# A change to a kernel

A Trainium2 kernel in raw Bass. Each change is traced through the code before it is run; then its result is given, and at the end why.

## The inputs

From the reference program:

~~~python
kernel_name = 'mk_seq_postln_d2_jaxref_r2_342a64'
~~~

The reference program's inputs, by name, type and shape:

~~~text
L0_attn_x: float32 [8, 1024, 512]
L0_attn_Wq: float32 [512, 128]
L0_attn_bq: float32 [128]
L0_attn_Wk: float32 [512, 128]
L0_attn_bk: float32 [128]
L0_attn_Wv: float32 [512, 128]
L0_attn_bv: float32 [128]
L0_attn_Wa: float32 [512, 1]
L0_attn_ba: float32 [1]
L0_attn_Wb: float32 [512, 1]
L0_attn_bb: float32 [1]
L0_attn_Wg: float32 [512, 128]
L0_attn_bg: float32 [128]
L0_attn_Wo: float32 [128, 512]
L0_attn_bo: float32 [512]
L0_ffn_qweights: int32 [6, 512, 512]
L0_ffn_scales: float32 [6, 512, 32]
L0_ffn_biases: float32 [6, 512]
L0_ffn_lora_a: float32 [6, 32, 512]
L0_ffn_lora_b: float32 [6, 512, 32]
L0_ffn_ln_gamma: float32 [3, 512]
L0_ffn_ln_beta: float32 [3, 512]
L1_attn_Wq: float32 [512, 512]
L1_attn_Wkv: float32 [512, 128]
L1_attn_Wk: float32 [128, 512]
L1_attn_Wv: float32 [128, 0]
L1_attn_Wo: float32 [512, 512]
L1_attn_q_g: float32 [32]
L1_attn_k_g: float32 [32]
L1_ffn_U1: float32 [512, 128]
L1_ffn_V1: float32 [128, 2048]
L1_ffn_b1: float32 [2048]
L1_ffn_U2: float32 [2048, 128]
L1_ffn_V2: float32 [128, 512]
L1_ffn_b2: float32 [512]
~~~

## The kernel

This version passes the check below. Parts that the changes do not touch are left out, as marked.

~~~python
import math
from contextlib import ExitStack
import concourse.bass as bass
from concourse import mybir
F32 = mybir.dt.float32
F32R = mybir.dt.float32r
I32 = mybir.dt.int32
U8 = mybir.dt.uint8
ALU = mybir.AluOpType
ACT = mybir.ActivationFunctionType
P = 128
LN_EPS = 1e-5
LO_ROW = 32
def wait(eng, sem, value):
    if isinstance(value, int) and value <= 0:
        return
    eng.wait_ge(sem, value)
# ... lines 18 to 39 left out
class KeptInSbuf:
    def __init__(self, nc, w, shape):
        batches, _, dim = shape
# ... lines 43 to 65 left out
def delta_rule_and_weights(nc, x, w, consts, masks, x1, q, kept):
# ... lines 67 to 69 left out
    GB = 4
    GROUPS = batches // GB
    CHUNKS = steps // P
    LEVELS = P.bit_length() - 1
# ... lines 74 to 86 left out
    with nc.cleanup_on_exit(), ExitStack() as ctx:
# ... lines 88 to 101 left out
        both, kvab_tile = [P, 2, GB, P], [P, GB, KV]
        gate, khat, kvab, DT, A, qkA, qkT, XZ, S, x_in, x_res = ([None] * GROUPS for _ in range(11))
        gate[0], khat[0], kvab[0], DT[0], qkA[0] = lay(W_at[0], [
# ... lines 105 to 107 left out
        qkT[0], XZ[0], S[0], A[0], diag = lay(W_at[1], [
            ("qkT0", both, F32), ("XZ0", four_slots, F32), ("S0", [P, GB, 2, P], F32), ("A0", wide_tile, F32), ("diag", wide_tile, F32)], W_at[2])
        *L, MnT, M_both, Z_both, mask_both, zeros = lay(W_at[2], [(f"L{i}", [P, PAIRS, P], F32) for i in range(1, LEVELS)] + [
            ("MnT", wide_tile, F32), ("M_both", [P, PAIRS, P], F32), ("Z_both", [P, PAIRS, P], F32), ("mask_both", [P, LEVELS, P], F32), ("zeros", [P, P], F32)], W_at[3])
# ... lines 112 to 114 left out
        w_lo, xT_hi, xT_lo, A[1], DT[1], UT = lay(W_at[4], [
            ("w_lo", [P, KT, COLS], F32R), ("xT_hi", [P, GB, KT, P], F32R), ("xT_lo", [P, GB, KT, P], F32R), ("A1", wide_tile, F32), ("DT1", wide_tile, F32),
            ("UT", wide_tile, F32)], W_at[6])
        mask, wo_st, sq = lay(kept.b_all_at, [("mask", [P, LEVELS, P], I32), ("wo_st", [P, dim], F32), ("sq", [P, P], F32)], kept.x_in_at)
        gate[1], khat[1], kvab[1], PT, S[1] = lay(kept.x_in_at, [
            ("gate1", wide_tile, F32), ("khat1", wide_tile, F32), ("kvab1", kvab_tile, F32), ("PT", wide_tile, F32), ("S1", [P, GB, 2, P], F32)], kept.free_at)
        (w_st, x_in[0], x_in[1], w_hi, qkT[1], XZ[1], bR, wU, qkA[1], og, ogT_hi, ogT_lo, z, x_res[0], x_res[1], wo_hi, wo_lo,
         scale, ss, ss_floor, rn, ab, stats, mv, veps, rstd, minus_half, eps, b_qg, minus_mean, shift, nought) = lay(kept.free_at, [
            ("w_st", [P, KT, COLS], F32), ("x_in0", [P, GB, dim], F32), ("x_in1", [P, GB, dim], F32), ("w_hi", [P, KT, COLS], F32R),
            ("qkT1", both, F32), ("XZ1", four_slots, F32), ("bR", wide_tile, F32), ("wU", wide_tile, F32), ("qkA1", both, F32),
# ... lines 125 to 127 left out
            ("ss", column, F32), ("ss_floor", column, F32), ("rn", column, F32), ("ab", [P, GB, 2], F32),
            ("stats", [P, GB, 6], F32), ("mv", [P, GB, 2], F32), ("veps", column, F32), ("rstd", column, F32),
# ... lines 130 to 132 left out
        ident = ident4[:, 0, :]
        level_L, = lay(at_of["wo_st"], [("level_L", [P, PAIRS, P], F32)], at_of["sq"])
# ... lines 135 to 153 left out
        pair = [p[:, :].rearrange("p (s z n) -> p s z n", s=2, z=2) for p in p_pair]
        pair4 = [p[:, :].rearrange("p (s n) -> p s n", s=GB) for p in p_pair]
# ... lines 156 to 165 left out
        def inverse_T(g, s):
            return state(g, s // 2)[:, X_B if s % 2 else Z_A, :]
# ... lines 168 to 175 left out
        Y_ps_of = [p_wide[:, 0:P], p_tr[1][:, 0:P]]
        X_ps_of = [p[:, 0:P] for p in p_pair]
        last_ps_of = [p[:, 0:P].rearrange("p (y n) -> p y n", y=2) for p in p_pair]
        kT_halves = [p[:, 0:2 * P].rearrange("p (s n) -> p s n", s=2) for p in p_tr]
        decay_halves = [p[:, 0:2 * P].rearrange("p (s n) -> p s n", s=2) for p in (p_wide, p_pj[1])]
        p_q, p_g = p_pj
# ... lines 182 to 188 stand in the diff
        prep_names = """scale_in unit_done small_in b_all_in lb_in la_early_in la_late_in x_first lb_hi_done lb_lo_done la_hi_done la_lo_done lbT_ps lbT_done
            dequant_done rows_used wT_ps W_hi_done W_lo_done""".split()
        w_ = {n: sem(f"weights_{n}") for n in prep_names}
        q_in = [sem(f"weights_q_in{l}") for l in range(QLAYERS)]
        x_in_dma = [sem(f"x_in_dma{g}") for g in range(GROUPS)]
        x_res_dma = [sem(f"x_res_dma{g}") for g in range(GROUPS)]
# ... lines 195 to 199 left out
        def state_used(c):
            return not isinstance(c, int) or c < CHUNKS - 1
        def rows(dram, c, g):
            return dram[g * GB:(g + 1) * GB, bass.ds(c * P, P), :].rearrange("b p d -> p b d")
        def order(text):
            pieces = []
            for word in text.split():
                what, *i = word.rstrip("'").split(".")
                i = tuple(int(v) for v in i)
# ... lines 209 to 216 stand in the diff
            Y.2.0 T.2.0 Y.2.1 T.2.1 attn.0.2' X.2.0 X.2.1 z.0' attn.1.0'
            Y.3.0 T.3.0 Y.3.1 T.3.1 attn.1.1' X.3.0 X.3.1 stats.0' attn.1.2'
            Y.4.0 T.4.0 Y.4.1 T.4.1 attn.2.0' X.4.0 X.4.1 z.1' attn.2.1'
            Y.5.0 T.5.0 Y.5.1 T.5.1 attn.2.2' X.5.0 X.5.1 z.2' stats.1' attn.3.0'
            Y.6.0 T.6.0 Y.6.1 T.6.1 attn.3.1' attn.3.2' inverse.0 inverse.1 z.3'""")
        def dequants(*tiles):
# ... lines 223 to 228 left out
        ORDER_PREVIOUS = with_more({
            ("norm", 1, 2): [("unit", 0, 0)] + dequants((0, 0)),
            ("norm", 3, 2): dequants((0, 1)),
            ("kh", 0, 0): dequants((0, 2), (0, 3))})
        ORDER_LAST = with_more({
            ("norm", 1, 2): dequants((1, 0)),
            ("norm", 3, 2): dequants((1, 1)),
            ("kh", 0, 0): dequants((1, 2), (1, 3)),
            ("X", (1, 1), 0): dequants((2, 0)),
            ("X", (2, 0), 0): [("la_hi", 0, 0)],
            ("X", (2, 1), 0): dequants((2, 1)),
            ("X", (3, 0), 0): [("la_hi", 1, 0)],
            ("stats", 0, 1): [("la_lo", 0, 0), ("lb_hi", 0, 0), ("lb_hi", 1, 0)],
            ("X", (4, 0), 0): dequants((2, 2)) + [("lb_hi", 2, 0), ("lb_lo", 0, 0)],
            ("z", 1, 1): [("norm", 0, 1), ("la_lo", 1, 0), ("la_hi", 2, 0)],
            ("X", (5, 0), 0): dequants((2, 3)) + [("la_hi", 3, 0)],
            ("stats", 1, 1): dequants((3, 0)) + [("la_lo", 2, 0)],
            ("inverse", 0, 0): [("la_lo", 3, 0), ("norm", 1, 1), ("KS", 0, 0)]})
        def tail(text):
            units = ((CHUNKS - 1, 1), (CHUNKS - 1, 0))
            order = []
            for word in text.split():
                what, *i = word.rstrip("'").split(".")
                i = tuple(int(v) for v in i)
# ... lines 253 to 259 stand in the diff
            tile.4.0 dequant.5.0 low.4.0 tile.4.1 dequant.5.1 low.4.1 tile.4.2 dequant.5.2 low.4.2 tile.4.3 dequant.5.3 low.4.3
            tile.5.0 low.5.0 tile.5.1 low.5.1 tile.5.2 low.5.2 tile.5.3 low.5.3 whole_banks""")
        RING = [piece[:2] for piece in TAIL if piece[0] in ("lbT", "tile")]
        EARLY_PIECES = len([piece for piece in TAIL[:TAIL.index(("ogT", 0, (CHUNKS - 1, 1)))] if piece[0] in ("lbT", "tile")])
        EARLY_BANKS = (p_tr[0], p_tr[1], p_pj[0], p_pj[1])
        LATE_BANKS = (p_tr[0], p_tr[1], p_wide, p_pair[0])
        RING_BANK = [EARLY_BANKS[n % 4] if n < EARLY_PIECES else LATE_BANKS[(n - EARLY_PIECES) % 4] for n in range(len(RING))]
        def ring_bank(*piece):
            return RING_BANK[RING.index(piece)]
        def ring_read(eng, bank, pieces):
            for n in reversed(range(pieces)):
                if RING_BANK[n] is bank:
                    what, i = RING[n]
                    if what == "lbT":
# ... lines 274 to 278 left out
        def ring_free(eng, *piece):
            n = RING.index(piece)
            bank = RING_BANK[n]
            if not ring_read(eng, bank, n):
                if bank is p_wide:
                    eng.wait_ge(s_["PT_done"], GROUPS * CHUNKS)
                elif bank is p_pair[0]:
                    eng.wait_ge(s_["inverse_done"], 2 * GROUPS * CHUNKS)
# ... lines 287 to 290 left out
        def run(eng, pieces):
            def preparation(*rounds, order=ORDER):
                for what, i, behind in order:
                    if what in pieces and behind < len(rounds):
                        pieces[what](*rounds[behind], i)
            preparation((0, 0))
            preparation((0, 1), (0, 0))
            with eng.Fori(1, CHUNKS - 1) as c:
                preparation((c, 0), (c - 1, 1), (c - 1, 0))
                preparation((c, 1), (c, 0), (c - 1, 1))
            preparation((CHUNKS - 1, 0), (CHUNKS - 2, 1), (CHUNKS - 2, 0), order=ORDER_PREVIOUS)
            preparation((CHUNKS - 1, 1), (CHUNKS - 1, 0), (CHUNKS - 2, 1), order=ORDER_LAST)
            for what, i, unit in TAIL:
                if what in pieces:
                    pieces[what](*unit, i)
        @block.sync
        def _(sp):
# ... lines 308 to 319 left out
            def store(c, g):
                for s in range(GB):
                    wait(sp, s_["x1_done"], GB * (GROUPS * c + g) + s + 1)
                    sp.dma_start(rows(x1, c, g)[:, s, :], z[:, s, :]).then_inc(x1_out[s], 16)
            def load(c, g):
                wait(sp, s_["xT_ps"], GB * (GROUPS * c + g - 1))
# ... lines 326 to 357 left out
            sp.wait_ge(s_["inverse_ps"], 2 * GROUPS * CHUNKS)
            for i, l in enumerate(kept.BIAS_LAYERS):
                sp.dma_start(kept.b_all[:, i, :], q["biases"][l:l + 1, :].to_broadcast([P, dim])).then_inc(w_["b_all_in"], 16)
            sp.wait_ge(s_["PT_ps"], GROUPS * CHUNKS)
# ... lines 362 to 379 left out
        def _(pool):
# ... lines 381 to 389 left out
            def root(c, g, h):
# ... lines 391 to 394 left out
            def identity(c, g, h):
                n = GROUPS * c + g
                if h == 0:
                    if not isinstance(n, int) or n > 1:
                        wait_apart(pool, s_["Y_ps"], 2 * (LEVELS - 1) * (n - 1), (s_["filled"], FILLED))
                    for h in range(PAIRS):
                        nc.gpsimd.tensor_copy(state(g, h)[:, X_A:X_B + 1, :], ident4[:, 0:2, :]).then_inc(s_["x_ident"], 1)
            def diag_(c, g, h):
# ... lines 403 to 405 left out
                nc.gpsimd.tensor_tensor(diag[:, half, :], ident4[:, half, :], ab[:, half, 1:2].to_broadcast([P, 2, P]), ALU.mult).then_inc(s_["diag_done"], 1)
            def part(c, g, i):
                if i == 2:
                    pool.wait_ge(s_["M_both_done"], 2 * (GROUPS * c + g) + 2)
                nc.gpsimd.tensor_tensor(M_part[i][:, :, :], M_both[:, :, :], mask_both[:, i, :].unsqueeze(1).to_broadcast([P, PAIRS, P]),
                                        ALU.mult).then_inc(s_["M_part_done"], 1)
            def kA(c, g, _):
# ... lines 413 to 415 left out
                nc.gpsimd.tensor_tensor(qkA[g][:, 1, :, :], qkT[g][:, 1, :, :], A[g][:, :, :], ALU.mult).then_inc(s_["kA_done"], 1)
            def qA(c, g, _):
# ... lines 418 to 420 left out
                nc.gpsimd.tensor_tensor(qkA[g][:, 0, :, :], qkT[g][:, 0, :, :], A[g][:, :, :], ALU.mult).then_inc(s_["qA_done"], 1)
            def ogT(c, g, _):
# ... lines 423 to 434 left out
            def residual(s):
                def piece(c, g, _):
# ... lines 437 to 441 left out
            def lb_lo(c, g, _):
# ... lines 443 to 452 left out
            run(pool, {"KS": residual(0), "U": residual(1), "PT": residual(2), "S": residual(3), "xT": identity, "root": root, "diag": diag_, "part": part, "kA": kA, "qA": qA, "ogT": ogT, "stats": stats_,
                       "lb_lo": lb_lo, "la_lo": la_lo})
        @block.scalar
        def _(act):
# ... lines 457 to 471 left out
            nc.scalar.activation(w_hi[:, :, :], w_st[:, :, :], ACT.Copy).then_inc(s_["w_hi_done"], 1)
            nc.scalar.activation(wo_hi[:, :], wo_st[:, :], ACT.Copy).then_inc(s_["w_hi_done"], 1)
            act.wait_ge(s_["b_in"], B_IN)
            act.wait_ge(s_["bank_written"], 2)
            def seed(c, g, s):
                n = GROUPS * c + g
                if s < 2:
                    wait(act, z_done[2 + s], n - 1)
                else:
                    act.wait_ge(s_["kv_done"], GB * n + s - 1)
                nc.scalar.activation(p_pj[s % 2][:, 0:KV], b_kvab[:, :], ACT.Copy).then_inc(s_["seeded"], 1)
            def xT(c, g, s):
                act.wait_ge(s_["xT_ps"], GB * (GROUPS * c + g) + s + 1)
                nc.scalar.activation(xT_hi[:, s, :, :], tr4[s % 2], ACT.Copy).then_inc(s_["xT_hi_done"], 1)
                seed(c, g, s)
            def square(c, g, s):
                n = GROUPS * c + g
                act.wait_ge(s_["kv_ps"], GB * n + s + 1)
                wait(act, s_["sq_done"], GB * n + s)
                nc.scalar.activation(sq[:, :], p_pj[s % 2][:, K_OF], ACT.Square,
                                     accum_out=ss[:, s:s + 1]).then_inc(s_["sq_done"], 1)
            def copy_(c, g, s):
                nc.scalar.activation(kvab[g][:, s, :], p_pj[s % 2][:, 0:KV], ACT.Copy).then_inc(s_["kv_done"], 1)
            def ab_(c, g, h):
# ... lines 496 to 498 left out
                nc.scalar.activation(ab[:, half, :], kvab[g][:, half, AB_OF], ACT.Sigmoid).then_inc(s_["ab_done"], 1)
            def q_out(c, g, _):
                act.wait_ge(s_["q_ps"], GROUPS * c + g + 1)
                nc.scalar.activation(qkT[g][:, 0, :, :], p_q[:, :].rearrange("p (s n) -> p s n", s=GB), ACT.Identity, bias=b_qg[:, 0:1]).then_inc(s_["q_done"], 1)
            def g_out(c, g, _):
                act.wait_ge(s_["g_ps"], GROUPS * c + g + 1)
                nc.scalar.activation(gate[g][:, :, :], p_g[:, :].rearrange("p (s n) -> p s n", s=GB), ACT.Sigmoid, bias=b_qg[:, 1:2]).then_inc(s_["g_done"], 1)
# ... lines 506 to 511 stand in the diff
            def ogT(c, g, _):
                act.wait_ge(s_["og_done"], GROUPS * c + g + 1)
                nc.scalar.activation(ogT_hi[:, :, :], og[:, :, :], ACT.Copy).then_inc(s_["ogT_hi_done"], 1)
            def T(c, g, at):
                i, h = at
                act.wait_ge(s_["Z_ps"], 2 * ((LEVELS - 1) * (GROUPS * c + g) + i - 1) + h + 1)
                if i < LEVELS - 1:
                    nc.scalar.activation(in_two(Z_both[:, h, :], i), T_ps_of(h, i), ACT.Copy).then_inc(s_["Z_done"], 1)
                else:
                    nc.scalar.activation(state(g, h)[:, Z_B:Z_A + 1, :], kk_halves[h], ACT.Copy).then_inc(s_["Z_done"], 1)
            def Y(c, g, at):
                i, h = at
                if i > 1:
                    act.wait_ge(s_["Y_ps"], 2 * ((LEVELS - 1) * (GROUPS * c + g) + i - 1) + h + 1)
                    nc.scalar.activation(L[i][:, h, :], Y_ps_of[h], ACT.Copy).then_inc(s_["L_done"], 1)
            def norm(c, g, s):
# ... lines 528 to 530 left out
            def lb_hi(c, g, i):
                act.wait_ge(w_["lb_in"], 16)
                part = slice(2 * KT * i, 2 * KT * (i + 1))
                nc.scalar.activation(lb3[:, part, 0:2, :], lb[:, part, :].unsqueeze(2).to_broadcast([P, 2 * KT, 2, RANK]), ACT.Copy).then_inc(w_["lb_hi_done"], 1)
            def la_hi(c, g, l):
                act.wait_ge(w_["la_early_in" if l < EARLY else "la_late_in"], 48)
                nc.scalar.activation(of_layer(la_early, la_late, l), of_layer(la_st_early, la_st_late, l), ACT.Copy).then_inc(w_["la_hi_done"], 1)
            def lbT_(c, g, l):
                act.wait_ge(w_["lbT_ps"], l + 1)
                nc.scalar.activation(of_layer(lbT_early, lbT_late, l), ring_bank("lbT", l)[0:STACK, :], ACT.Copy).then_inc(w_["lbT_done"], 1)
            def tile(c, g, i):
# ... lines 542 to 548 stand in the diff
            dve.wait_ge(s_["w_hi_done"], 2)
            nc.vector.tensor_tensor(w_lo[:, :, :], w_st[:, :, :], as_f32(w_hi[:, :, :]), ALU.subtract).then_inc(s_["w_lo_done"], 1)
            nc.vector.tensor_tensor(wo_lo[:, :], wo_st[:, :], as_f32(wo_hi[:, :]), ALU.subtract).then_inc(s_["w_lo_done"], 1)
            settled = (s_["filled"], FILLED)
            dve.wait_ge(*settled)
            def xT(c, g, s):
                dve.wait_ge(s_["xT_hi_done"], GB * (GROUPS * c + g) + s + 1)
                nc.vector.tensor_tensor(xT_lo[:, s, :, :], tr4[s % 2], as_f32(xT_hi[:, s, :, :]),
                                        ALU.subtract).then_inc(s_["xT_lo_done"], 1)
            def root(c, g, h):
                n = GROUPS * c + g
                half = slice(2 * h, 2 * h + 2)
                if isinstance(c, int) and (c, g, h) == (0, 0, 0):
                    dve.wait_ge(s_["mask_in"], 16)
                    nc.vector.tensor_copy(mask_f32[:, :, :], mask[:, :, :]).then_inc(s_["mask_f32_done"], 1)
                dve.wait_ge(s_["sq_done"], GB * n + 2 * h + 2)
                nc.vector.tensor_scalar(ss_floor[:, half], ss[:, half], 1e-24, None, ALU.max).then_inc(s_["floor_done"], 1)
            def decay(c, g, h):
# ... lines 567 to 569 left out
                for s in (2 * h, 2 * h + 1):
                    nc.vector.tensor_tensor_scan(DT[g][:, s, :], decay_halves[h][:, s % 2, :], diag[:, s, :], 0.0, ALU.mult, ALU.add).then_inc(s_["DT_done"], 1)
            def A_(c, g, h):
                for s in (2 * h, 2 * h + 1):
                    nc.vector.tensor_tensor_scan(A[g][:, s, :], decay_halves[h][:, s % 2, :], zeros[:, :], 1.0, ALU.mult, ALU.add).then_inc(s_["A_done"], 1)
            def kh(c, g, h):
# ... lines 576 to 579 left out
                nc.vector.tensor_tensor(khat[g][:, half, :], kvab[g][:, half, K_OF], rn[:, half].unsqueeze(2).to_broadcast([P, 2, P]), ALU.mult).then_inc(s_["khat_done"], 1)
            def MnT_(c, g, h):
# ... lines 582 to 584 left out
                if isinstance(c, int) and (c, g, h) == (0, 0, 0):
                    dve.wait_ge(s_["mask_f32_done"], 1)
                    dve.wait_ge(s_["mask_ps"], 1)
                    nc.vector.tensor_tensor(mask_both[:, 0:4, :], mask_f32[:, 0:4, :], pair4[0], ALU.add)
                    nc.vector.tensor_tensor(mask_both[:, 4:, :], mask_f32[:, 4:, :], pair4[1][:, 0:LEVELS - 4, :], ALU.add).then_inc(s_["mask_done"], 1)
                if h == 0:
                    dve.wait_ge(s_["x_ident"], PAIRS * n + PAIRS)
                dve.wait_ge(s_["DT_done"], GB * n + 2 * h + 2)
                nc.vector.scalar_tensor_tensor(MnT[:, two, :], kk_halves[h], -1.0, DT[g][:, two, :], ALU.mult, ALU.mult).then_inc(s_["MnT_done"], 1)
            mask_bits = mask_both[:, :, :].bitcast(I32)
            def X0(c, g, h):
                n = GROUPS * c + g
                if isinstance(c, int) and (c, g, h) == (0, 0, 0):
                    dve.wait_ge(s_["mask_done"], 1)
                    dve.wait_ge(s_["w_ident"], 1)
                wait_apart(dve, s_["MnT_done"], 2 * n + h + 1, settled)
                nc.vector.copy_predicated(every_second(state(g, h)[:, X_B, :], 1), every_second(mask_bits[:, 0, :], 1), every_second(MnT[:, 2 * h + 1, :], 1))
# ... lines 602 to 604 left out
                nc.vector.tensor_tensor(M_both[:, h, :], X_ps_of[h], MnT[:, 2 * h, :], ALU.add).then_inc(s_["M_both_done"], 1)
            def Y(c, g, at):
# ... lines 607 to 609 left out
                wait_apart(dve, s_["Y_ps"], 2 * ((LEVELS - 1) * (GROUPS * c + g) + i - 1) + h + 1, settled)
                nc.vector.copy_predicated(L[i][:, h, :], mask_bits[:, i, :], Y_ps_of[h]).then_inc(s_["L_done"], 1)
            def X(c, g, at):
                i, h = at
                dve.wait_ge(s_["X_ps"], 2 * ((LEVELS - 2) * (GROUPS * c + g) + i - 1) + h + 1)
                nc.vector.tensor_tensor(X_of(g, h, i), in_two(X_ps_of[h], i), X_of(g, h, i), ALU.add).then_inc(s_["X_done"], 1)
            def inverse(c, g, h):
                n = GROUPS * c + g
                dve.wait_ge(s_["inverse_ps"], 2 * n + h + 1)
                dve.wait_ge(s_["Z_done"], 2 * (LEVELS - 1) * n + 2 * (LEVELS - 2) + h + 1)
                both = state(g, h)[:, X_B::2, P // 2:]
                nc.vector.tensor_tensor(both, last_ps_of[h], both, ALU.add).then_inc(s_["inverse_done"], 1)
            def KS(c, g, _):
# ... lines 623 to 629 stand in the diff
                nc.vector.tensor_tensor(wU[:, :, :], pair4[0], DT[g][:, :, P - 1:P].to_broadcast([P, GB, P]), ALU.mult).then_inc(s_["wU_done"], 1)
            def PT_(c, g, _):
                dve.wait_ge(s_["PT_ps"], GROUPS * c + g + 1)
                nc.vector.tensor_tensor(PT[:, :, :], wide, DT[g][:, :, :], ALU.mult).then_inc(s_["PT_done"], 1)
            def O(c, g, _):
                n = GROUPS * c + g
                dve.wait_ge(s_["O_ps"], n + 1)
                nc.vector.tensor_tensor(og[:, :, :], small, gate[g][:, :, :], ALU.mult).then_inc(s_["og_done"], 1)
            def new_S(c, g, h):
                if not state_used(c):
                    return
# ... lines 641 to 647 stand in the diff
                if s == 0:
                    dve.wait_ge(s_["res_done"], GB * n + GB)
                wait(dve, x1_out[s], 16 * n)
                dve.wait_ge(attn_ps[s], n + 1)
                nc.vector.tensor_tensor(z[:, s, :], p_pj[s % 2][:, :], x_res[g][:, s, :], ALU.add).then_inc(z_done[s], 1)
            def stats_(c, g, s):
                n = GROUPS * c + g
                dve.wait_ge(z_done[s], n + 1)
                nc.vector.bn_stats(stats[:, s, :], z[:, s, :]).then_inc(s_["stats_done"], 1)
                wait_apart(dve, s_["stats_done"], GB * n + s + 1, settled)
                nc.vector.bn_aggr(mv[:, s, :], stats[:, s, :]).then_inc(s_["mv_done"], 1)
            def unit_(c, g, _):
# ... lines 660 to 662 left out
            def dequant(c, g, i):
                l, k = i
                dve.wait_ge(q_in[l], 16)
                tile = rows_of[l % 4][:, k, :].rearrange("p (g n) -> p g n", g=QGROUPS)
                nc.vector.scalar_tensor_tensor(tile, tile.bitcast(I32), QUANT_STEP, scale[:, l, k, :].unsqueeze(2).to_broadcast([P, QGROUPS, dim // QGROUPS]),
                                               ALU.subtract, ALU.mult).then_inc(w_["dequant_done"], 1)
            def low(c, g, i):
# ... lines 670 to 676 stand in the diff
            pe.wait_ge(s_["consts_in"], 16)
            pe.wait_ge(s_["filled"], FILLED)
            mm = nc.tensor.matmul
            for i in range(2):
                mm(p_pj[i][:, :], ident, ident4[:, :, :].rearrange("p s n -> p (s n)"), start=True, stop=True).then_inc(s_["bank_written"], 1)
            def xT(c, g, s):
                n = GROUPS * c + g
# ... lines 684 to 687 left out
                for k in range(KT):
                    last = nc.tensor.transpose(tr4[s % 2][:, k, :], x_in[g][:, s, k * P:(k + 1) * P], ident)
                last.then_inc(s_["xT_ps"], 1)
            def kv(c, g, s):
# ... lines 692 to 697 left out
                for k in range(KT):
                    mm(out, xT_hi[:, s, k, :], w_hi[:, k, cols], start=False, stop=False, skip_group_check=True)
                    mm(out, xT_hi[:, s, k, :], w_lo[:, k, cols], start=False, stop=False, skip_group_check=True)
                pe.wait_ge(s_["xT_lo_done"], GB * n + s + 1)
                for k in range(KT):
                    last = mm(out, xT_lo[:, s, k, :], w_hi[:, k, cols], start=False, stop=k == KT - 1, skip_group_check=True)
                last.then_inc(s_["kv_ps"], 1)
            def columns_product(out, cols, k, part):
                weights, moving = ((w_hi, xT_hi), (w_lo, xT_hi), (w_hi, xT_lo))[part]
                return mm(out[:, :], weights[:, k, cols], moving[:, :, k, :], start=k == part == 0, stop=k == KT - 1 and part == 2)
# ... lines 708 to 723 left out
            def decay(c, g, h):
                n = GROUPS * c + g
                if h == 0:
                    wait(pe, s_["PT_done"], n)
# ... lines 728 to 730 left out
                for s in (2 * h, 2 * h + 1):
                    last = nc.tensor.transpose(decay_halves[h][:, s % 2, :], ab[:, s, 0:1].to_broadcast([P, P]), ident)
                last.then_inc(s_["decay_ps"], 1)
            def kT(c, g, h):
                n = GROUPS * c + g
                if isinstance(c, int) and (c, g, h) == (0, 0, 0):
                    pe.wait_ge(s_["mask_f32_done"], 1)
                    for i in range(LEVELS):
                        last = nc.tensor.transpose(pair4[i // 4][:, i % 4, :], mask_f32[:, i, :], ident)
                    last.then_inc(s_["mask_ps"], 1)
                pe.wait_ge(s_["khat_done"], 2 * n + h + 1)
                for s in (2 * h, 2 * h + 1):
                    last = nc.tensor.transpose(kT_halves[h][:, s % 2, :], khat[g][:, s, :], ident)
                last.then_inc(s_["kT_ps"], 1)
            def kk(c, g, h):
                n = GROUPS * c + g
                pe.wait_ge(s_["kT_done"], 2 * n + h + 1)
                if h == 0:
                    wait(pe, s_["og_done"], n)
                for s in (2 * h, 2 * h + 1):
                    last = mm(kk_halves[h][:, s % 2, :], qkT[g][:, 1, s, :], qkT[g][:, 1, s, :], start=True, stop=True)
                last.then_inc(s_["kk_ps"], 1)
            def M(c, g, h):
                n = GROUPS * c + g
                pe.wait_ge(s_["MnT_done"], 2 * n + h + 1)
                if h == 0:
                    pe.wait_ge(s_["A_done"], GB * n + 2)
                    wait(pe, s_["S_done"], min(GB * n, STATES) if isinstance(n, int) else GB * n)
                    if isinstance(n, int) and n > 0:
                        pe.wait_ge(s_["UT_done"], n)
                    if isinstance(n, int) and n == 0:
                        pe.wait_ge(s_["mask_done"], 1)
                nc.tensor.transpose(Y_ps_of[h], MnT[:, 2 * h, :], ident)
                nc.tensor.transpose(X_ps_of[h], MnT[:, 2 * h + 1, :], ident).then_inc(s_["M_ps"], 1)
            def x_made(n, i, h):
                if i == 1:
                    pe.wait_ge(s_["W0_done"], 2 * n + h + 1)
                else:
                    pe.wait_ge(s_["X_done"], 2 * ((LEVELS - 2) * n + i - 2) + h + 1)
            def T(c, g, at):
                i, h = at
                x_made(GROUPS * c + g, i, h)
                nc.tensor.transpose(kk_halves[h][:, 0, :], state(g, h)[:, X_B, :], ident)
                nc.tensor.transpose(kk_halves[h][:, 1, :], state(g, h)[:, X_A, :], ident).then_inc(s_["Z_ps"], 1)
            def Y(c, g, at):
# ... lines 776 to 778 left out
                if i == 1:
                    pe.wait_ge(s_["M_both_done"], 2 * n + h + 1)
                else:
                    pe.wait_ge(s_["M_part_done"], (LEVELS - 2) * n + i - 1)
                stationary = M_both if i == 1 else M_part[i]
                mm(in_two(Y_ps_of[h], i), stationary[:, h, :], X_of(g, h, i), start=True, stop=True).then_inc(s_["Y_ps"], 1)
            def X(c, g, at):
                i, h = at
                e = 2 * ((LEVELS - 1) * (GROUPS * c + g) + i - 1) + h + 1
                pe.wait_ge(s_["Z_done"], e)
                pe.wait_ge(s_["L_done"], e)
                mm(X_ps_of[h], Z_both[:, h, :], L[i][:, h, :], start=True, stop=True).then_inc(s_["X_ps"], 1)
            def inverse(c, g, h):
                i = LEVELS - 1
                e = 2 * ((LEVELS - 1) * (GROUPS * c + g) + i - 1) + h + 1
                pe.wait_ge(s_["Z_done"], e)
                pe.wait_ge(s_["L_done"], e)
                mm(last_ps_of[h][:, 0, :], state(g, h)[:, Z_B, :], L[i][:, h, P // 2:], start=True, stop=True)
                mm(last_ps_of[h][:, 1, :], L[i][:, h, :], state(g, h)[:, Z_A, P // 2:], start=True, stop=True).then_inc(s_["inverse_ps"], 1)
# ... lines 798 to 804 stand in the diff
            def U(c, g, _):
                n = GROUPS * c + g
                pe.wait_ge(s_["inverse_done"], 2 * n + 2)
                pe.wait_ge(s_["bR_done"], n + 1)
# ... lines 809 to 819 stand in the diff
                    last = mm(wide[:, s, :], UT[:, s, :], qkT[g][:, 0, s, :], start=True, stop=True)
                last.then_inc(s_["PT_ps"], 1)
            def O(c, g, _):
                n = GROUPS * c + g
                pe.wait_ge(s_["qA_done"], n + 1)
                for s in range(GB):
                    mm(small[:, s, :], S[g][:, s, 0, :], qkA[g][:, 0, s, :], start=s == 0, stop=False, skip_group_check=True)
                pe.wait_ge(s_["PT_done"], n + 1)
                for s in range(GB):
                    last = mm(small[:, s, :], khat[g][:, s, :], PT[:, s, :], start=False, stop=s == GB - 1, skip_group_check=True)
                last.then_inc(s_["O_ps"], 1)
            def S_(c, g, _):
                if not state_used(c):
# ... lines 833 to 841 stand in the diff
                s, part = at if isinstance(at, tuple) else (at, None)
                n = GROUPS * c + g
                if not part:
                    pe.wait_ge(s_["ogT_lo_done"], n + 1)
                    if s >= 2:
                        pe.wait_ge(z_done[s - 2], n + 1)
                    elif not isinstance(n, int) or n < GROUPS * CHUNKS - 1:
# ... lines 849 to 852 left out
                for i, (weights, moving) in enumerate(((ogT_hi, wo_hi), (ogT_hi, wo_lo), (ogT_lo, wo_hi))):
                    if part is None or i == part:
                        last = mm(out, weights[:, s, :], moving[:, :], start=i == 0, stop=i == 2)
                        if i == 2:
                            last.then_inc(attn_ps[s], 1)
            def lbT_(c, g, l):
                if l == 0:
                    pe.wait_ge(w_["lb_lo_done"], 1)
                ring_free(pe, "lbT", l)
                for k in range(KT):
                    last = nc.tensor.transpose(ring_bank("lbT", l)[0:STACK, k * P:(k + 1) * P], as_f32(lb3[:, KT * l + k, :, :]).rearrange("p c r -> p (c r)"), ident)
                last.then_inc(w_["lbT_ps"], 1)
            def tile(c, g, i):
# ... lines 866 to 870 left out
                for k in range(KT):
                    last = mm(out[:, k * P:(k + 1) * P], rows_of[l % 4][:, k, j * P:(j + 1) * P], ident, start=k == 0, stop=False, is_transpose=True, skip_group_check=True)
# ... lines 873 to 875 left out
                    pe.wait_ge(w_["la_lo_done"], l + 1)
                    pe.wait_ge(w_["lbT_done"], l + 1)
                mm(out[:, :], of_layer(la_early, la_late, l)[:, j * P:(j + 1) * P], of_layer(lbT_early, lbT_late, l), start=False, stop=True,
                   skip_group_check=True).then_inc(w_["wT_ps"], 1)
            def whole_banks(c, g, _):
                pe.wait_ge(s_["UT_done"], GROUPS * c + g + 1)
                pe.wait_ge(s_["ogT_lo_done"], GROUPS * c + g + 1)
# ... lines 883 to 889 stand in the diff
    LAYERS = kept.LAYERS
    BLOCKS = LAYERS // 2
    R = kept.R
    RT = R // P
    STREAMS = 2
    STEPS = chunk_steps // P
    assert dim == 512 and RT == KT == 4 and STREAMS * RT == batches and BLOCKS == 3
    with nc.cleanup_on_exit(), ExitStack() as ctx:
# ... lines 898 to 907 left out
        ident = kept.ident4[:, 0, :]
# ... lines 909 to 920 left out
        stats = per_stream("stats", [P, RT, 6])
# ... lines 922 to 927 left out
        S = [{n: sem(f"{n}_{m}") for n in names} for m in range(STREAMS)]
# ... lines 929 to 974 left out
        def run(eng, stages, order, closing):
            for what, m, b, i, behind in order:
                if not behind and what in stages:
                    stages[what](0, m, b, i)
            with eng.Fori(1, STEPS) as t:
                for what, m, b, i, behind in order:
                    if what in stages:
                        stages[what](t - behind, m, b, i)
            for word in closing.split():
                what, _, i = word.partition(".")
                i = int(i or 0)
                if what == "leave":
                    stages[what](STEPS - 1, 1, LAST, i)
                else:
                    stages[what](i)
# ... lines 990 to 992 left out
        def lin_free(eng, t, *piece):
# ... lines 994 to 999 left out
            wait(eng, S[m][signal], count)
        last_leaves = [lin_of["leave", 1, LAST, r] for r in range(RT)]
        dead = {"W0": (S[1]["lin_ps"], RT * (BLOCKS * (STEPS - 1) + 1)), "W1": (S[1]["mlp_ps"], KT * ((BLOCKS - 1) * (STEPS - 1) + 1)),
# ... lines 1003 to 1022 left out
        def _(sp):
# ... lines 1024 to 1050 left out
        def _(pool):
# ... lines 1052 to 1065 left out
            run(pool, {"up": up, "leave": leave}, ORDER, "leave.0 leave.1 leave.2 leave.3")
            mlp["gpsimd"](pool)
        @block.scalar
        def _(act):
            def enter(t, m, b, k):
                s = S[m]
                act.wait_ge(s["xT_ps"], KT * t + k + 1)
                nc.scalar.activation(h_hi[m][:, k, :], tr[k][:, :], ACT.Copy).then_inc(s["h_hi_done"], 1)
# ... lines 1074 to 1079 left out
            def down(t, m, b, k):
# ... lines 1081 to 1085 left out
                nc.scalar.activation(h_hi[m][:, k, :], h(m, k), ACT.Copy).then_inc(s["h_hi_done"], 1)
            def seed(t, m, b, r):
                lin_free(act, t, "up", m, b, r)
                nc.scalar.activation(lin_of["up", m, b, r][:, :], b_all[:, BIAS_LAYERS.index(2 * b), :], ACT.Copy).then_inc(S[m]["seeded"], 1)
# ... lines 1090 to 1095 left out
            run(act, {"enter": enter, "turn": turn, "down": down, "seed": seed, "up": up, **first}, ORDER_ACT,
                "U1 V1 U2 xT.0 xT.1 V2 xT.2 xT.3 P")
            steps_of_mlp()
        @block.vector
        def _(dve):
# ... lines 1101 to 1107 left out
            def row_stats(t, m, b, r, src):
                s = S[m]
                n = RT * ((BLOCKS + 1) * t + b) + r
                nc.vector.bn_stats(stats[m][:, r, :], src).then_inc(s["stats_done"], 1)
                wait_apart(dve, s["stats_done"], n + 1, (filled, 1))
                nc.vector.bn_aggr(mv[m][:, r, :], stats[m][:, r, :]).then_inc(s["mv_done"], 1)
            def up(t, m, b, r):
# ... lines 1115 to 1117 left out
                if b == 0 and r == 0:
                    wait(dve, s["x_out"], 16 * t)
# ... lines 1120 to 1158 left out
            run(dve, {"enter": enter, "up": up, "turn": turn, "down": down, "leave": leave, **first}, ORDER_DVE,
                "leave.0 xT.0 xT.1 U1 leave.1 xT.2 xT.3 leave.2 V1.0 U2.0 P leave.3")
            steps_of_mlp()
        @block.tensor
        def _(pe):
            mm = nc.tensor.matmul
            def enter(t, m, b, k):
                s = S[m]
                if k == 0:
                    wait(pe, x_in_dma[m], 16 * t)
                if m == 0:
                    wait(pe, S[1]["g_lo_done"], KT * (BLOCKS * t - 1) + k + 1)
                else:
                    pe.wait_ge(S[0]["h_lo_done"], KT * BLOCKS * t + k + 1)
                for r in range(RT):
                    last = nc.tensor.transpose(tr[k][:, r * P:(r + 1) * P], x_in[m][:, r, k * P:(k + 1) * P], ident)
                last.then_inc(s["xT_ps"], 1)
            def up(t, m, b, r):
# ... lines 1177 to 1179 left out
                for k in range(KT):
# ... lines 1181 to 1183 left out
                    mm(out, x_hi, W_hi[2 * b][:, k, :], start=False, stop=False, skip_group_check=True)
                    mm(out, x_hi, W_lo[2 * b][:, k, :], start=False, stop=False, skip_group_check=True)
                    last = mm(out, x_lo, W_hi[2 * b][:, k, :], start=False, stop=k == KT - 1, skip_group_check=True)
                last.then_inc(s["lin_ps"], 1)
            def turn(t, m, b, k):
# ... lines 1189 to 1197 left out
                for r in range(RT):
                    last = nc.tensor.transpose(tr[k][:, r * P:(r + 1) * P], y[m][:, r, k * P:(k + 1) * P], ident)
                last.then_inc(s["yT_ps"], 1)
            def down_part(t, m, b, j, chunks):
# ... lines 1202 to 1204 left out
                for k in chunks:
                    if j == 0:
                        pe.wait_ge(s["g_lo_done"], KT * (BLOCKS * t + b) + k + 1)
                    mm(out, W_hi[2 * b + 1][:, k, cols], g_hi[m][:, k, :], start=k == 0, stop=False)
                    mm(out, W_lo[2 * b + 1][:, k, cols], g_hi[m][:, k, :], start=False, stop=False)
                    last = mm(out, W_hi[2 * b + 1][:, k, cols], g_lo[m][:, k, :], start=False, stop=k == KT - 1)
# ... lines 1211 to 1216 left out
            def leave_part(t, m, b, r, chunks):
# ... lines 1218 to 1220 left out
                for k in chunks:
                    if r == 0:
                        pe.wait_ge(s["g_lo_done"], KT * (BLOCKS * t + b) + k + 1)
                    mm(out, g_hi[m][:, k, span], W_hi[2 * b + 1][:, k, :], start=False, stop=False, skip_group_check=True)
                    mm(out, g_hi[m][:, k, span], W_lo[2 * b + 1][:, k, :], start=False, stop=False, skip_group_check=True)
                    last = mm(out, g_lo[m][:, k, span], W_hi[2 * b + 1][:, k, :], start=False, stop=k == KT - 1, skip_group_check=True)
                return last
            def leave_residual(t, m, b, r):
# ... lines 1229 to 1232 left out
                for k in range(KT):
                    mm(out[:, k * P:(k + 1) * P], h(m, k)[:, r * P:(r + 1) * P], ident, start=k == 0, stop=False, is_transpose=True, skip_group_check=True)
# ... lines 1235 to 1247 left out
            run(pe, {"enter": enter, "up": up, "turn": turn, "down": down, "head": head, "leave": leave, **first}, ORDER_PE,
                "leave.0 xT.0 xT.1 leave.1 xT.2 xT.3 leave.2 P leave.3")
            steps_of_mlp()
def low_rank_mlp(nc, sem_of, x3, w, out, kept, rows, tr, last_leaves, dead, at_of):
# ... lines 1252 to 1256 left out
    RT = R // P
# ... lines 1258 to 1294 left out
    eps, minus_half, stats, mv, veps, rstd = lay(at_of["free"], [
        ("eps", [P, RT], F32), ("minus_half", [P, RT], F32), ("stats", [P, RT, 6], F32), ("mv", [P, RT, 2], F32), ("veps", [P, RT], F32),
        ("rstd", [P, RT], F32)], nc.sbuf_usable_end)
    ident = kept.ident4[:, 0, :]
# ... lines 1299 to 1303 left out
    s_ = {n: sem(n) for n in names}
# ... lines 1305 to 1320 left out
    def load_weights(sp):
        sp.wait_ge(*dead["W0"])
# ... lines 1323 to 1390 left out
    def scalar(act):
        def weight(n):
            act.wait_ge(w_in[n], 16)
            nc.scalar.activation(w_hi[n][:], w_st[n][:], ACT.Copy).then_inc(s_["w_hi_done"], 1)
        def enter(u, k):
            act.wait_ge(s_["xT_ps"], KT * u + k + 1)
            nc.scalar.activation(xT_hi[:, k, :], p_io[k % 2][:, :], ACT.Copy).then_inc(s_["xT_hi_done"], 1)
        def enter_p(u, i):
            act.wait_ge(s_["p_ps"], u + 1)
            nc.scalar.activation(p_hi[i][:, :], p_p[:, :], ACT.Copy).then_inc(s_["p_hi_done"], 1)
        def leave_q(u, i):
            act.wait_ge(s_["g_used"], FT * u + FT)
            nc.scalar.activation(q_hi[:, :], p_q[i][:, :], ACT.Copy).then_inc(s_["q_hi_done"], 1)
# ... lines 1404 to 1423 left out
        return {**{n: lambda _, n=n: weight(n) for n in HI_ORDER}, "xT": lambda k: enter(0, k), "P": lambda _: enter_p(0, 0)}, all_steps
    def vector(dve):
# ... lines 1426 to 1442 left out
        def leave(t, i, r):
            u = 2 * t + i
            n = RT * u + r + 1
            if r == 0:
                dve.wait_ge(s_["res_done"], RT * u + RT)
                wait(dve, x_out[i], 16 * t)
# ... lines 1449 to 1451 left out
            if r == 0:
                wait(dve, s_["x_done"], RT * u)
            nc.vector.bn_stats(stats[:, r, :], z[i][:, r, :]).then_inc(s_["stats_done"], 1)
            wait_apart(dve, s_["stats_done"], n, FILLED)
            nc.vector.bn_aggr(mv[:, r, :], stats[:, r, :]).then_inc(s_["mv_done"], 1)
# ... lines 1457 to 1487 left out
        return {"xT": lambda k: enter(0, k), "P": lambda _: enter_p(0, 0), **{n: lambda i, n=n: low_part(n, i) for n in ("U1", "V1", "U2")}}, all_steps
    def tensor(pe):
        mm = nc.tensor.matmul
        def thrice(out, lhs, rhs, first, last):
            mm(out, lhs[0], rhs[0], start=first, stop=False)
            mm(out, lhs[0], rhs[1], start=False, stop=False)
            return mm(out, lhs[1], rhs[0], start=False, stop=last)
        def enter(t, i, k):
# ... lines 1496 to 1503 left out
            else:
                wait(pe, s_["z_done"], RT * (u - 1) - 1 + k)
            for r in range(RT):
                last = nc.tensor.transpose(p_io[k % 2][:, r * P:(r + 1) * P], x_in[i][:, r, k * P:(k + 1) * P], ident)
# ... lines 1508 to 1513 left out
        def q_part(u, i, e):
            pe.wait_ge(s_["g_lo_done"], FT * u + e + 1)
            if e == 0:
                wait(pe, s_["q_lo_done"], u - 1)
# ... lines 1518 to 1553 left out
        def first_p(_):
# ... lines 1555 to 1564 left out
        return {"xT": lambda k: enter(0, 0, k), "P": first_p}, all_steps
# ... lines 1566 to 1597 left out
~~~

## The check

Each version is built for the chip and then run in the instruction-level simulator with its race detector on. The run must end, and the outputs must be finite and agree with the reference within bounds. A version can fail by a data race, a semaphore race, a deadlock, NaN or inf, wrong values, a read of memory that it has not written, or a refusal by the build. The simulator fills memory that was never written with NaN and refuses most reads of bytes that still belong to an earlier tile.

## Change 1, to the kernel above

~~~diff
--- before.py
+++ after.py
@@ -182,7 +182,7 @@
         names = """consts_in mask_in w_ident w_in b_in bo_in res_done w_hi_done w_lo_done bank_written seeded filled
             xT_ps xT_hi_done xT_lo_done kv_ps sq_done floor_done kv_done ab_done rn_done khat_done
             kT_ps kT_done q_ps q_done g_ps g_done decay_ps diag_done DT_done A_done kA_done qA_done kk_ps MnT_done M_ps W0_done
-            x_ident mask_f32_done mask_ps mask_done M_both_done M_part_done Y_ps L_done Z_ps Z_done X_ps X_done inverse_ps inverse_done KS_ps bR_done U_ps UT_ps wU_done UT_done PT_ps PT_done
+            x_ident mask_f32_done mask_ps mask_done M_both_done M_part_done Y_ps L_done Z_ps Z_done X_ps X_done inverse_ps inverse_done KS_ps bR_done U_ps UT_ps wU_done ST_ps ST_done UT_done PT_ps PT_done
             S_ps S_done O_ps og_done ogT_hi_done ogT_lo_done stats_done mv_done
             mean_done veps_done rstd_done shift_done x1_done""".split()
         s_ = {n: sem(n) for n in names}
@@ -209,8 +209,8 @@
                 pieces.append((what, i if len(i) > 1 else i[0], word.count("'")))
             return pieces
         ORDER = order("""
-            xT.0 xT.1 KS.0' kv.0 sq.0 copy.0 stats.2'' U.0' xT.2 kv.1 sq.1 copy.1 ab.0 root.0 diag.0 stats.3'' PT.0' xT.3 norm.0'' norm.1''
-            S.0' kv.2 sq.2 copy.2 decay.0 kh.0 A.0 O.0' kT.0 kv.3 sq.3 copy.3 new_S.0' root.1 ab.1 diag.1 new_S.1' ogT.0'
+            xT.0 xT.1 KS.0' kv.0 sq.0 copy.0 stats.2'' U.0' xT.2 kv.1 sq.1 copy.1 ab.0 wU.0' ST.0'' root.0 diag.0 PT.0' stats.3'' xT.3 norm.0'' norm.1''
+            kv.2 sq.2 copy.2 S.0' decay.0 kh.0 A.0 O.0' kT.0 kv.3 sq.3 copy.3 new_S.0' root.1 ab.1 diag.1 new_S.1' ogT.0'
             q.0 q.1 q.2 kk.0 MnT.0 kh.1 decay.1 q.3 q.4 q.5 q.6 q.7 q.8 kT.1 A.1 M.0 W0.0 q.9 q.10 q.11 kk.1 qout.0 MnT.1 g.0 g.1 g.2 M.1 g.3 g.4 g.5 W0.1
             part.2 part.3 part.4 part.5 part.6 kA.0 g.6 g.7 g.8 g.9 g.10 g.11 qA.0 norm.2'' norm.3''
             Y.1.0 T.1.0 Y.1.1 T.1.1 gout.0 attn.0.0' X.1.0 X.1.1  attn.0.1'
@@ -253,7 +253,7 @@
                 order.append((what, i if len(i) > 1 else i[0] if i else 0, units[word.count("'")]))
             return order
         TAIL = tail("""
-            stats.2' lbT.0 stats.3' lbT.1 U tile.0.0 norm.2' norm.3' lbT.2 PT low.0.0 tile.0.1 S new_S.0 new_S.1 low.0.1 tile.0.2 O low.0.2 tile.0.3 lbT.3 low.0.3
+            stats.2' lbT.0 stats.3' lbT.1 U wU tile.0.0 norm.2' norm.3' lbT.2 PT low.0.0 tile.0.1 S new_S.0 new_S.1 low.0.1 tile.0.2 O low.0.2 tile.0.3 lbT.3 low.0.3
             ogT dequant.3.1 tile.1.0 low.1.0 attn.0 tile.1.1 attn.1 z.0 stats.0 low.1.1 tile.1.2 z.1 attn.2 low.1.2 stats.1 norm.0 tile.1.3 attn.3 z.2 low.1.3
             tile.2.0 stats.2 norm.1 z.3 low.2.0 tile.2.1 stats.3 norm.2 low.2.1 tile.2.2 la_hi.4 la_lo.4 dequant.3.2 norm.3 low.2.2 tile.2.3 la_hi.5 la_lo.5
             dequant.3.3 lbT.4 low.2.3 tile.3.0 dequant.4.0 lbT.5 low.3.0 tile.3.1 dequant.4.1 low.3.1 tile.3.2 dequant.4.2 low.3.2 tile.3.3 dequant.4.3 low.3.3
@@ -506,6 +506,11 @@
             def U(c, g, _):
                 act.wait_ge(s_["UT_ps"], GROUPS * c + g + 1)
                 nc.scalar.activation(UT[:, :, :], pair4[1], ACT.Copy).then_inc(s_["UT_done"], 1)
+            def ST(c, g, _):
+                if not state_used(c):
+                    return
+                act.wait_ge(s_["ST_ps"], GROUPS * c + g + 1)
+                nc.scalar.activation(S[g][:, :, 1, :], pair4[1], ACT.Copy).then_inc(s_["ST_done"], 1)
             def kT(c, g, h):
                 act.wait_ge(s_["kT_ps"], 2 * (GROUPS * c + g) + h + 1)
                 nc.scalar.activation(qkT[g][:, 1, 2 * h:2 * h + 2, :], kT_halves[h], ACT.Copy).then_inc(s_["kT_done"], 1)
@@ -542,7 +547,7 @@
                 l, j = i
                 act.wait_ge(w_["wT_ps"], KT * l + j + 1)
                 nc.scalar.activation(kept.W_hi[l][:, j, :], ring_bank("tile", i)[:, :], ACT.Copy).then_inc(w_["W_hi_done"], 1)
-            run(act, {"xT": xT, "ab": ab_, "sq": square, "copy": copy_, "qout": q_out, "gout": g_out, "U": U, "kT": kT, "ogT": ogT, "T": T, "Y": Y, "norm": norm,
+            run(act, {"xT": xT, "ab": ab_, "sq": square, "copy": copy_, "qout": q_out, "gout": g_out, "U": U, "ST": ST, "kT": kT, "ogT": ogT, "T": T, "Y": Y, "norm": norm,
                       "lb_hi": lb_hi, "la_hi": la_hi, "lbT": lbT_, "tile": tile})
         @block.vector
         def _(dve):
@@ -623,7 +628,7 @@
                 n = GROUPS * c + g
                 dve.wait_ge(s_["KS_ps"], n + 1)
                 nc.vector.tensor_tensor(bR[:, :, :], kvab[g][:, :, V_OF], wide, ALU.subtract).then_inc(s_["bR_done"], 1)
-            def U(c, g, _):
+            def wU_(c, g, _):
                 if not state_used(c):
                     return
                 dve.wait_ge(s_["U_ps"], GROUPS * c + g + 1)
@@ -641,7 +646,7 @@
                 n = GROUPS * c + g
                 dve.wait_ge(s_["S_ps"], 2 * n + h + 1)
                 for s in (2 * h, 2 * h + 1):
-                    nc.vector.scalar_tensor_tensor(S[g][:, s, :, :], S[g][:, s, :, :], A[g][:, s, P - 1:P], pair[s // 2][:, s % 2, :, :],
+                    nc.vector.scalar_tensor_tensor(S[g][:, s, 0, :], S[g][:, s, 0, :], A[g][:, s, P - 1:P], pair[s // 2][:, s % 2, 0, :],
                                                    ALU.mult, ALU.add).then_inc(s_["S_done"], 1)
             def z_(c, g, s):
                 n = GROUPS * c + g
@@ -670,7 +675,7 @@
                 l, j = i
                 dve.wait_ge(w_["W_hi_done"], KT * l + j + 1)
                 nc.vector.tensor_tensor(kept.W_lo[l][:, j, :], ring_bank("tile", i)[:, :], as_f32(kept.W_hi[l][:, j, :]), ALU.subtract).then_inc(w_["W_lo_done"], 1)
-            run(dve, {"xT": xT, "root": root, "decay": decay, "kh": kh, "A": A_, "MnT": MnT_, "W0": X0, "Y": Y, "X": X, "inverse": inverse, "KS": KS, "U": U, "PT": PT_, "O": O, "new_S": new_S,
+            run(dve, {"xT": xT, "root": root, "decay": decay, "kh": kh, "A": A_, "MnT": MnT_, "W0": X0, "Y": Y, "X": X, "inverse": inverse, "KS": KS, "wU": wU_, "PT": PT_, "O": O, "new_S": new_S,
                       "z": z_, "stats": stats_, "unit": unit_, "dequant": dequant, "low": low})
         @block.tensor
         def _(pe):
@@ -798,7 +803,7 @@
             def KS(c, g, _):
                 n = GROUPS * c + g
                 pe.wait_ge(s_["kA_done"], n + 1)
-                wait(pe, s_["S_done"], GB * (n - 1))
+                wait(pe, s_["ST_done"], n - 1)
                 for s in range(GB):
                     last = mm(wide[:, s, :], qkA[g][:, 1, s, :], S[g][:, s, 1, :], start=True, stop=True)
                 last.then_inc(s_["KS_ps"], 1)
@@ -809,11 +814,21 @@
                 for s in range(GB):
                     last = mm(pair4[1][:, s, :], bR[:, s, :], inverse_T(g, s), start=True, stop=True)
                 last.then_inc(s_["UT_ps"], 1)
+            def wU_(c, g, _):
                 if not state_used(c):
                     return
+                pe.wait_ge(s_["UT_done"], GROUPS * c + g + 1)
                 for s in range(GB):
-                    last = mm(pair4[0][:, s, :], inverse_T(g, s), bR[:, s, :], start=True, stop=True)
+                    last = nc.tensor.transpose(pair4[0][:, s, :], UT[:, s, :], ident)
                 last.then_inc(s_["U_ps"], 1)
+            def ST(c, g, _):
+                if not state_used(c):
+                    return
+                pe.wait_ge(s_["S_done"], GB * (GROUPS * c + g + 1))
+                pe.wait_ge(s_["UT_done"], GROUPS * c + g + 2)
+                for s in range(GB):
+                    last = nc.tensor.transpose(pair4[1][:, s, :], S[g][:, s, 0, :], ident)
+                last.then_inc(s_["ST_ps"], 1)
             def PT_(c, g, _):
                 pe.wait_ge(s_["UT_done"], GROUPS * c + g + 1)
                 for s in range(GB):
@@ -833,9 +848,9 @@
                     return
                 n = GROUPS * c + g
                 pe.wait_ge(s_["wU_done"], n + 1)
+                wait(pe, s_["ST_done"], n)
                 for s in range(GB):
-                    mm(pair[s // 2][:, s % 2, 0, :], wU[:, s, :], khat[g][:, s, :], start=True, stop=True)
-                    last = mm(pair[s // 2][:, s % 2, 1, :], khat[g][:, s, :], wU[:, s, :], start=True, stop=True)
+                    last = mm(pair[s // 2][:, s % 2, 0, :], wU[:, s, :], khat[g][:, s, :], start=True, stop=True)
                     if s % 2:
                         last.then_inc(s_["S_ps"], 1)
             def attn(c, g, at):
@@ -883,7 +898,7 @@
                 for out in (p_small, p_pair[1]):
                     mm(out[:, :], la_late[:, 0, 0:P], lbT_late[:, 0, :], start=True, stop=True)
             run(pe, {"xT": xT, "kv": kv, "q": q_, "g": g_, "decay": decay, "kT": kT, "kk": kk, "M": M, "Y": Y, "T": T, "X": X, "inverse": inverse,
-                     "KS": KS, "U": U, "PT": PT_, "S": S_, "O": O, "attn": attn, "lbT": lbT_, "tile": tile, "whole_banks": whole_banks})
+                     "KS": KS, "U": U, "wU": wU_, "ST": ST, "PT": PT_, "S": S_, "O": O, "attn": attn, "lbT": lbT_, "tile": tile, "whole_banks": whole_banks})
 def quantised_and_low_rank_steps(nc, x1, w, x3, w_last, out, kept):
     batches, chunk_steps, dim = x1.shape
     KT = dim // P
~~~

### Trace

1. Hunks in order, without judgement.
- Names: adds semaphores ST_ps and ST_done.
- ORDER: adds wU.0' and ST.0'' after ab.0; PT.0' now precedes stats.3''; S.0' moves from before kv.2 to after copy.2.
- TAIL: adds wU after U.
- Scalar: new ST copies pair4[1] to S[g][:, :, 1, :]; run dictionary gains it.
- Vector: U is renamed wU_; new_S updates only slot 0 of S; dictionary key changes.
- Tensor: KS waits ST_done >= n-1 in place of S_done; U keeps only the UT product; wU_ transposes UT into pair4[0]; ST transposes S slot 0 into pair4[1]; S_ waits ST_done >= n and writes only z=0; dictionary gains both.

2. Names and parsing. "wU.0'" yields ("wU", 0, 1) and "ST.0''" yields ("ST", 0, 2). In tail, "wU" has no index and `i[0] if i else 0` gives 0. Engines without the key skip it through `if what in pieces`. No with_more key shown names a moved piece. The methods are wU_, so the tile wU is not shadowed. Parsing holds.

3. Is the value right? UT = bR^T · inverse_T, since a matmul computes lhsT.T @ rhs. The old pair4[0] was inverse_T^T · bR, which is the transpose of that. The new pair4[0] transposes UT, so it gives the same U. For the state, slot 0 accumulates wU^T·khat and slot 1 accumulated khat^T·wU, both scaled by the per-partition value A[..., P-1:P]. Slot 1 is the transpose of slot 0 provided that scale is the same on every partition. A scans decay_halves, which are transposes of ab[:, s, 0:1] broadcast over P columns; after the transpose all rows are alike, so A's last column is uniform. The equality holds, up to rounding.

4. Unit numbering. Round n prepares unit n, with ' meaning n-1 and '' meaning n-2. ST of unit m runs in round m+2, and KS of unit m+2 runs in round m+3. KS of unit k waits ST_done >= k-1, so units 0..k-2 are copied, including the one in its own group. For k=0 and 1 the target is <= 0, and slot 1 holds its initial state, which the old KS also read for those units; the fill itself is left out, but PE waits `s_["filled"], FILLED`.

5. First trips. Round (0,0) has one unit and (0,1) two, so `behind < len(rounds)` drops ST. Round 2, (c=1, g=0), runs ST for unit 0: S_done >= 4, given by new_S.0'/1' of unit 0 in round 1; UT_done >= 2, given by U.0' of unit 1 earlier in round 2. Both producers precede it on their queues. ACT's U precedes ST in ORDER, and PE's U precedes wU and ST. No cycle there.

6. Middle trip, round n, on PE: KS', kv.0, U', xT.2, kv.1, wU', ST'', PT', xT.3, kv.2, S'. ACT: U', xT.2, sq.1, copy.1, ab.0, ST'', xT.3. DVE: KS', stats.2'', xT.2, wU', root.0, PT', stats.3'', xT.3. PE's wU waits for ACT's U, which needs only UT_ps. PE's kv.1 needs DVE's xT.1, before wU. PE's kv.2 needs DVE's xT.2, also before wU. S' waits wU_done >= n (unit n-1, plus one) and ST_done >= n-1; ST of unit n-2 brings exactly n-1. DVE's PT waits PT_ps, issued by PE before xT.3. The deadlock suspicion finds no cycle.

7. PSUM bank p_pair[1]. U's product is read by ACT's U; ST overwrites only after UT_done >= (n-2)+2 = n, which includes unit n-1. ACT then reads ST's result; S' writes the bank after ST_done. While DVE reads p_pair[0] for wU, PE writes p_pair[1], wide or p_pj; S' returns to p_pair[0] only after wU_done. The bank-collision rule of the Trainium skill's PSUM page is kept by these waits.

8. Last trip: does something else write p_pair[1] with no wait on ST? In round 2·CHUNKS-1, ST'' is unit (CHUNKS-2, 1), which is used, so it runs; S' is unit (CHUNKS-1, 0), so S_ returns before its wait. The next writer is M.1, into X_ps_of[1]. M waits S_done capped at STATES and UT_done, neither of which covers the ST copy. However, kk.1 stands before M.1 on PE and waits `s_["kT_done"], 2 * n + h + 1`; ACT increments kT_done from copies issued after ST. The PSUM page describes ScalarE's queue as strict FIFO, which alone is an issue order. A completion edge is also wanted: the same ACT/PE chain has kv.3 waiting xT_hi_done 4n+4, again from a later ACT instruction, so this too leans on ACT completing in order. The Trainium skill does not state that outright for ACT; its back-to-back overlap is given as about 93 ns, far shorter than the chain of PE transposes, ACT copies and DVE products between. This is an ordering without its own semaphore.

9. Same round, KS of the last unit (ORDER_LAST adds ("KS", 0, 0)): target ST_done >= 2·CHUNKS-2. Used units number 2·(CHUNKS-1), the same figure, all issued by then. It also gives PE a direct wait. The count closes.

10. S in SBUF. ST reads slot 0 after S_done for its unit. The next writer of that slot is new_S two units later, after a later S_ps from PE. ACT's write of slot 1 follows ST_ps, which PE raises after the KS that read the old slot 1. O reads slot 0 before new_S: DVE's O waits O_ps n+1 and precedes new_S. O's need for unit n-2's state is met by M's S_done wait in round n.

11. Removed waits. KS lost S_done; ST holds a wait for it, and ST_done follows. U lost its pair4[0] product; inverse_done and bR_done still stand at U, and wU follows U in PE order, so last_ps_of[0] has been read. UT's readers (wU, PT) precede the next UT_ps on PE. bR's reader precedes the next KS_ps.

12. Pool uses "KS", "U", "PT", "S" as residual pieces, so PT' and stats.3'' swap there. Both bodies are mostly left out. They concern different units (n-1 and n-2), and x_res is per group; res_done still counts residuals in order. Nothing printed breaks.

13. TAIL's wU returns on PE and DVE because c = CHUNKS-1. ST is absent and not needed: no unit uses the state afterwards. RING takes only lbT and tile, so banks are unchanged.

14. Legality: transposes are fp32 from SBUF to PSUM with ident; ACT reads PSUM and writes a strided SBUF slot; scalar_tensor_tensor has one PSUM input. Two semaphores are added; the full count cannot be formed from the printed lines.

15. Weighing: no certain fault is found. The riskiest access is the last ST copy of p_pair[1] against M.1, closed by kk.1's kT_done wait behind ACT order. The forecast is a pass, with remaining doubt in the left-out pool and wait lines.

Verdict before the run: it passes the check (chance of passing: 85 in 100).

### Result

The version passed the check. It also gave the right result on a Trainium2 chip.

## Why change 1 passed

A near version failed with a data race:

~~~text
PsumBankConflict: PSUM bank conflict (core 0): Activation READ(delta_p_pair1) and the earlier PE WRITE(delta_p_pair1) both use PSUM bank 7, partitions 0-31, and nothing orders them: the earlier instruction is PE instruction #2979 and engine Activation is only synchronized with PE instructions through #2959.
Prior Instruction I-4572 :  PE Matmult out=[dt.float32@delta_p_pair1_set+384:[[512, 128], [1, 128]]] in=[dt.float32@kept_ident4_61_set:[[512, 128], [1, 128]], dt.float32@delta_S1_106_set+768:[[1024, 128], [1, 128]]] start_tensor_calc=True stop_tensor_calc=True is_transpose=True tile_size=(128, 128) tile_position=(0, 0)  update:S[delta_ST_ps]++1
[cut]
~~~

From that version to this one:

~~~diff
--- before.py
+++ after.py
@@ -826,4 +826,5 @@
                     return
                 pe.wait_ge(s_["S_done"], GB * (GROUPS * c + g + 1))
+                pe.wait_ge(s_["UT_done"], GROUPS * c + g + 2)
                 for s in range(GB):
                     last = nc.tensor.transpose(pair4[1][:, s, :], S[g][:, s, 0, :], ident)
~~~

The fragile place is bank `p_pair[1]`. ACT's `U` copies the UT product out of `pair4[1]`, and PE's new `ST` then writes `pair4[1]`. The line that keeps them apart is `pe.wait_ge(s_["UT_done"], GROUPS * c + g + 2)` in `ST`.

In most rounds the wait is already covered: `wU_` for unit n-1 stands earlier on PE and waits for the same count, n. In the last round, however, `wU.0'` is unit (CHUNKS-1, 0), so `if not state_used(c): return` leaves before its wait. `ST.0''` is unit (CHUNKS-2, 1) and does run. There the `ST` wait is the only guard.

The near version drops exactly that line. The message's write reads `delta_S1`, group 1, at output offset 384, which is s=3. From the last UT product, `xT.2` has 4 transposes, `kv.1` 12 printed matmuls and `ST` 4. That is 20 in all, as from #2959 to #2979, if the left-out `xT` and `kv` lines issue none and waits are not numbered. So the reader is likely `U`; the part of the message shown names its engine and bank, not its instruction.

The deciding rule is the message's and the Trainium skill's PSUM page's: two engines on one bank and quadrant must be ordered.

The trace in hindsight. Step 7 decided it: it put `UT_done >= (n-2)+2 = n` between ACT's read and the `ST` write. That count is right. It did not note that in the last round this wait stands alone because `wU_` returns early.

No step's conclusion is false. Step 7's list of what PE writes while DVE reads `p_pair[0]` leaves out `tr4`, which `xT.3` writes before `S'`; this changes nothing for `p_pair[1]`. Step 8's "kv.3 waiting xT_hi_done 4n+4" rests on left-out lines; the printed `kv` wait is on `xT_lo_done`, which DVE raises after waiting for `xT_hi_done`. The result settles, for the check, step 8's doubt over ACT order before `M.1` and the left-out Pool lines of step 12.

To carry over. When a new producer reuses a PSUM bank behind a piece that can return early, check the rounds where that piece is skipped: its wait is skipped too, so the new producer needs its own unless another wait already covers that access.
